# A change to a kernel

A Trainium2 kernel in raw Bass. Each change is traced through the code before it is run; then its result is given, and at the end why.

## The inputs

The reference program's inputs, by name, type and shape:

~~~text
x: float32 [64, 128, 64]
adj: float32 [64, 128, 128]
L0_gnn_W1: float32 [150, 64]
L0_gnn_b1: float32 [64]
L0_gnn_W2: float32 [64, 64]
L0_gnn_b2: float32 [64]
L1_gnn_weight: float32 [4, 1, 64, 64]
L1_gnn_bias: float32 [1, 1, 64]
~~~

## The kernel

This version passes the check below. Parts that the changes do not touch are left out, as marked.

~~~python
import numpy as np
import concourse.bass as bass
from concourse import mybir
from contextlib import ExitStack
B, N, F = 64, 128, 64
W = N + F
NRBF = 150
LOG2 = float(np.log(2.0))
EPS = 1e-5
TILES = N // 2
OCT = 8
OCTETS = TILES // OCT
# ... lines 13 to 17 left out
GROUPS = B // 8
# ... lines 19 to 27 left out
for n, (first, size) in enumerate(SETS):
# ... lines 29 to 32 left out
    for lev in levels:
        live = sum(c > 2 * lev for c in caps)
        LEVELS.append((n, lev, live, ITEMS))
        ITEMS += live
    SET_END.append(ITEMS)
# ... lines 38 to 54 left out
def runs_of_block(bk):
    lo, hi = OCT * STARTS[bk], OCT * (STARTS[bk] + SIZES[bk])
    out = []
    for n, lev, live, at in LEVELS:
# ... lines 59 to 64 left out
        else:
            out.append((a, 1, b - a, tile, lev))
# ... lines 67 to 70 left out
for bk in range(NBLK):
    want = sorted({(2 * lev // 8, tile) for _, n, live, first, lev0 in runs_of_block(bk)
                   for lev in range(lev0, lev0 + n) for tile in range(first, first + live)})
    for k, tile in want:
        team = next(m for m in TEAMS if tile in m)
        for j in range(k + 1):
            if (team, j) not in ROUNDS:
                ROUNDS.append((team, j))
    NEEDED.append(max(ROUNDS.index((next(m for m in TEAMS if tile in m), k)) for k, tile in want) + 1)
# ... lines 80 to 105 left out
KCH = 3
# ... lines 107 to 115 left out
GR = 8
DEG_STEPS = [(17, 27), (29, UNITS - 5)]
DEG_TAKEN = [27, UNITS - 4]
HG = GR // 2
LOGBUFS = 2
PIECES = [(g, 0, GR) for g in range(B // GR - 1)] + [(B // GR - 1, 0, GR // 2), (B // GR - 1, GR // 2, GR)]
# ... lines 122 to 124 left out
def runs_of_unit(q):
    out = []
    for n, lev, live, at in LEVELS:
        a, b = max(at, OCT * q), min(at + live, OCT * q + OCT)
        if a < b:
            out.append((a - OCT * q, b - a, SETS[n][0] + a - at, lev == 0))
    return out
WCOLS = [("w1f", F), ("w2bd", 2 * F), ("w1bd", 2 * F), ("b1c", 1), ("b2c", 1), ("kbias", 1), ("zeros", 64),
         ("ident", 128), ("b2row", 2 * F), ("ncap", 128), ("twice", 64)]
LALL = 4 * F + (KCH - 1) * 128 + F
# ... lines 135 to 143 left out
def build(nc, vx, at, at16, c_w, c_q, c_g, c_l, c_e, out):
# ... lines 145 to 149 left out
    with ctx:
# ... lines 151 to 159 left out
        X = sb("X", [128, B, F])
        SRTF = sb("SRTF", [128, FIX, SLOTMAX])
        SRT = sb("SRT", [128, TILES - FIX, SLOTROW])
# ... lines 163 to 185 left out
        b2rows = sb("b2rows", [BROWS, 2 * F], bf16)
# ... lines 187 to 191 left out
        wu = sb("wu", [128, 4, F])
# ... lines 193 to 196 left out
        C1 = sb("C1", [128, F])
# ... lines 198 to 208 left out
        dinv = sb("dinv", [128, B])
# ... lines 210 to 212 left out
        flag = sb("flag", [1, 1], i32)
# ... lines 214 to 217 left out
        def small(buf, k, n=1):
            piece = buf[:, 512 * k:512 * (k + n)]
            return piece.rearrange("p (n b c) -> p n b c", n=n, b=GR) if n > 1 else \
                piece.rearrange("p (b c) -> p b c", b=GR)
        ef, hf, yf = (w[:, :, :].rearrange("p k m -> p (k m)") for w in (e, h, y))
        x1s = small(hf, 0, 2)
        x1t = hf[:, 1024:2048].rearrange("p (k b i) -> p k b i", k=2, b=GR // 2)
        VCOLS = V[:, :, :].rearrange("p t w -> p (t w)")
        US = [buf.rearrange("p (b w c) -> p b w c", b=GR, w=4)
              for buf in (ef, yf, VCOLS[:, B * N + LOGBUFS * GR * N:B * N + (LOGBUFS + 2) * GR * N])]
# ... lines 228 to 231 left out
        xc2s = small(SRT[:, :, :].rearrange("p t s -> p (t s)")[:, 0:1024], 0, 2)
        sm = sb("sm", [128, 2, GR])
        vs = sb("vs", [128, 2, GR])
        lnv = sb("lnv", [128, 2, GR])
        rs = sb("rs", [128, 2, GR])
        rsq = sb("rsq", [128, GR])
# ... lines 238 to 248 left out
        wl = cl[:, 0:4 * F].rearrange("p (k m) -> p k m", k=4)
        w1bdx = cl[:, 4 * F:4 * F + (KCH - 1) * 128].rearrange("p (c m) -> p c m", c=KCH - 1)
        biasr = cl[:, 4 * F + (KCH - 1) * 128:]
# ... lines 252 to 260 left out
        LB = VCOLS[:, B * N:B * N + LOGBUFS * GR * N].rearrange("p (k m b) -> p k m b", k=LOGBUFS, b=GR)
# ... lines 262 to 268 left out
        ROWS2 = Z2[:, 512:512 + 2 * F]
        QF = PM[:, :].rearrange("p (b c) -> p b c", b=GR)
        QT = PTPf[:, :].rearrange("p (b i) -> p b i", b=GR // 2)
        QU = Z1[:, :].rearrange("p (k s m) -> p s k m", k=2, s=2)
        P2, P1, P0 = (z.rearrange("p (b c) -> p b c", b=GR) for z in (Z0[:, 0:512], Z0[:, 512:1024], Z2[:, 0:512]))
        names = """s_ptz s_blank s_ones s_mem s_pt0 s_cg s_w s_cst s_wabs s_diag s_setA s_setP s_rowA s_rowP
                   s_rank s_mask s_kt s_keyr s_krn s_rk s_sel s_idx s_rt s_xid s_x s_perm s_degr s_sqd s_sqr s_sqt s_sq
                   s_arg s_e s_z1 s_t s_h s_z2 s_y s_p s_run s_mr s_mx s_gath s_split s_parts s_ptt s_pt s_deg s_d s_di s_lts
                   s_dz s_chk s_flp s_fl s_wl s_wl2 s_ch s_gch
                   g_x g_load g_d g_split g_tr g_pt g_arg g_e g_z g_zb g_sp g_ab g_t g_l g_h g_acc g_parts
                   g_clean g_done g_root g_cut g_turn g_back""".split()
        S = {n: sem(n) for n in names}
        groups = "log fold sf vx xc1 sq1 vs1 lv1 rs1 x1 xt xte p2 s2 p1 s1".split()
        pieces = "p0 xc2 xd2 xb2 sq2 vs2 lv2 rs2 fin".split()
        halves = "u uc".split()
        AGAIN = {**{n: GROUPS for n in groups}, **{n: len(PIECES) for n in pieces},
                 **{n: 2 * GROUPS for n in halves}, "out": 16 * len(PIECES), "ch": 2 * GROUPS}
        FAST = {n: 0 for n in AGAIN}
# ... lines 287 to 308 left out
        def first_parts(eng, part, dist, square, rest, rest2):
            eng.tensor_tensor(square, dist, dist, ALU.mult)
            eng.tensor_copy(part[:, 0], dist)
            return eng.tensor_tensor(part[:, 3], dist, dist, ALU.mult)
# ... lines 313 to 321 left out
        def _(sp):
# ... lines 323 to 337 left out
            def store(T):
                for n, (g, lo, hi) in enumerate(PIECES):
                    sp.wait_ge(S["fin"], T["fin"] + n + 1)
                    graphs = slice(GR * g + lo, GR * g + hi)
                    sp.dma_start(out[graphs, :, :].rearrange("b i c -> i b c"), X[:, graphs, :])\
                        .then_inc(S["out"], 16)
            sp.wait_ge(S["s_fl"], 1)
            general = sp.value_load(flag[0:1, 0:1])
            store(FAST)
            with sp.If(general != 0):
                sp.wait_ge(S["out"], len(PIECES) * 16)
# ... lines 349 to 356 left out
                sp.wait_ge(S["out"], AGAIN["out"] + len(PIECES) * 16)
            sp.wait_ge(S["out"], len(PIECES) * 16)
        @block.scalar
        def _(act):
# ... lines 361 to 375 left out
            nc.scalar.activation(h0, t0, ACT.Ln, bias=1.0).then_inc(S["s_setA"], 1)
# ... lines 377 to 381 left out
            nc.scalar.activation(phi0, tq, ACT.Ln, bias=1.0).then_inc(S["s_setA"], 1)
# ... lines 383 to 390 left out
            def ln_z1(q, k):
                act.wait_ge(S["s_t"], q + 1)
                nc.scalar.activation(h[:, k, :], t[:, :], ACT.Ln, bias=1.0).then_inc(S["s_h"], 1)
# ... lines 394 to 413 left out
                    ln_z1(q - 1, (q - 1) % 2)
            exp_rbf(4, 0)
            exp_z1(3, 1)
            exp_z2(1, 1, wait=False)
            ln_z1(3, 1)
            exp_rbf(5, 1)
            exp_z1(4, 0)
            exp_z2(2, 0)
            ln_z1(4, 0)
            with act.Fori(3, UNITS // 2 - 1) as m:
                for k in range(2):
                    exp_rbf(2 * m + k, k)
                    exp_z1(2 * m + k - 1, 1 - k)
                    exp_z2(2 * m + k - 3, 1 - k)
                    ln_z1(2 * m + k - 1, 1 - k)
            for k in range(2):
                q = UNITS - 2 + k
                exp_rbf(q, k)
                exp_z1(q - 1, 1 - k)
                exp_z2(q - 3, 1 - k)
                ln_z1(q - 1, 1 - k)
            exp_z1(UNITS - 1, 1)
            exp_z2(UNITS - 3, 1)
# ... lines 437 to 443 stand in the diff
                    nc.scalar.activation(LB[:, g % LOGBUFS, :, :], PRODUCTS[:, :, GR * g:GR * g + GR], function)\
                        .then_inc(S["log"], 1)
                def copy_x1t(g):
                    act.wait_ge(S["xt"], T["xt"] + g + 1)
                    if g >= 2:
                        act.wait_ge(S["u"], T["u"] + 2 * g - 2)
                    nc.scalar.activation(x1t[:, g % 2, :, :], QT, ACT.Copy).then_inc(S["xte"], 1)
                def copy_terms(k):
                    g = k // 2
                    act.wait_ge(S["u"], T["u"] + k + 1)
                    if g >= len(US):
                        act.wait_ge(S["xc2"], T["xc2"] + g - len(US) + 1)
                    half = US[g % len(US)][:, HG * (k % 2):HG * (k % 2) + HG, :, :]
                    nc.scalar.activation(half.rearrange("p (s k) w c -> p s k (w c)", k=2), QU, ACT.Copy)\
                        .then_inc(S["uc"], 1)
                def squares1(g):
                    act.wait_ge(S["xc1"], T["xc1"] + g + 1)
                    if g >= 1:
                        act.wait_ge(S["vs1"], T["vs1"] + g)
                    nc.scalar.activation(sq1, xc1, ACT.Square).then_inc(S["sq1"], 1)
                def root(n, k, graphs, ready, logs_done, done):
                    act.wait_ge(S[ready], T[ready] + n + 1)
                    nc.scalar.activation(lnv[:, k, graphs], vs[:, k, graphs], ACT.Ln, bias=epsc[:, :], scale=1.0 / F)\
                        .then_inc(S[logs_done], 1)
                    act.wait_ge(S[logs_done], T[logs_done] + n + 1)
                    nc.scalar.activation(rs[:, k, graphs], lnv[:, k, graphs], ACT.Exp, scale=-0.5).then_inc(S[done], 1)
                def root1(g):
                    if g >= 1:
                        act.wait_ge(S["x1"], T["x1"] + g)
                    root(g, 0, slice(0, GR), "vs1", "lv1", "rs1")
                def root2(n):
                    if n >= 1:
                        act.wait_ge(S["fin"], T["fin"] + n)
                    root(n, 1, slice(*PIECES[n][1:]), "vs2", "lv2", "rs2")
                def squares2(n):
                    g, lo, hi = PIECES[n]
                    act.wait_ge(S["xb2"], T["xb2"] + n + 1)
                    if g >= 1 and lo == 0:
                        act.wait_ge(S["vs2"], T["vs2"] + n)
# ... lines 483 to 490 stand in the diff
                squares1(1)
                copy_x1t(0)
                root1(1)
                copy_terms(0)
                copy_terms(1)
                logs(3)
                squares1(2)
                copy_x1t(1)
# ... lines 499 to 504 stand in the diff
                        copy_terms(2 * g + 2)
                    if g + 3 < GROUPS:
                        squares1(g + 3)
                    if g + 3 < GROUPS:
                        root1(g + 3)
                    if g + 1 < GROUPS:
                        copy_terms(2 * g + 3)
                    if g + 5 < GROUPS:
                        logs(g + 5)
                    if g >= 1:
                        squares2(g - 1)
                    if g + 2 < GROUPS:
                        copy_x1t(g + 2)
                root2(GROUPS - 2)
                squares2(GROUPS - 1)
                root2(GROUPS - 1)
                squares2(GROUPS)
                root2(GROUPS)
            def degree_roots():
                act.wait_ge(S["s_d"], 2)
                nc.scalar.activation(lnd[:, :], deg[:, :], ACT.Ln).then_inc(S["s_di"], 1)
# ... lines 526 to 535 stand in the diff
                        act.wait_ge(S["g_arg"], KCH * m + c + 1)
                        nc.scalar.activation(e[:, 0, :], Z0[:, :], ACT.Exp).then_inc(S["g_e"], 1)
                    for layer in range(2):
                        act.wait_ge(S["g_ab"], 2 * m + layer + 1)
                        nc.scalar.activation(t[:, :], y[:, 0, :], ACT.Exp, scale=-1.0).then_inc(S["g_t"], 1)
                        act.wait_ge(S["g_t"], 2 * m + layer + 1)
                        nc.scalar.activation(h[:, 1, :], t[:, :], ACT.Ln, bias=1.0).then_inc(S["g_l"], 1)
                act.wait_ge(S["g_done"], 1)
                tail(AGAIN, ACT.Copy)
        @block.tensor
        def _(pe):
            def mm(o, w, r, start=True, stop=True):
                return nc.tensor.matmul(o, w, r, start=start, stop=stop)
            def keep_awake(n, bank=Z2):
                for _ in range(n):
                    mm(bank[:, 0:512], blank[:, 0:128], blank[:, :])
            def setup_rows(n):
                if n == 0:
                    pe.wait_ge(S["s_mem"], 1)
                    pe.wait_ge(S["s_w"], 16)
                else:
                    pe.wait_ge(S["s_rowA"], n)
                mm(ROWS2, nlw[:, :], w2bd, stop=False)
                last = mm(ROWS2, oner[0:1, :], b2row, start=False, stop=n == 0)
# ... lines 560 to 682 left out
                    pe.wait_ge(S["s_rowA"], 3)
                if q >= 2:
                    layer2(q - 2)
                for bk in following:
                    transpose_block(bk)
                    if STARTS[bk] == q + 1:
                        args(q + 1)
                if q == 1:
                    select_rows(0)
                for part, (begin, end) in enumerate(DEG_STEPS):
                    if begin <= q < end:
                        if part and q == begin:
                            pe.wait_ge(S["s_d"], part)
                        lo, hi = (HB * part + (q + n - begin) * HB // (end - begin) for n in range(2))
                        last = row_degrees(lo, hi)
                        if q == end - 1:
                            last.then_inc(S["s_deg"], 1)
                if q == UNITS - 1:
                    transpose_roots()
            layer2(UNITS - 2)
            pe.wait_ge(S["s_t"], UNITS)
            keep_awake(3, Z1)
            layer2(UNITS - 1)
# ... lines 706 to 711 stand in the diff
                    if g >= 1:
                        pe.wait_ge(S["sf"], T["sf"] + g)
                    for b in range(GR):
                        last = mm(QF[:, b, :], LB[:, g % LOGBUFS, :, b], twice)
                    last.then_inc(S["fold"], 1)
                def transpose_x1(g):
                    pe.wait_ge(S["x1"], T["x1"] + g + 1)
                    if g >= 1:
                        pe.wait_ge(S["xte"], T["xte"] + g)
                    pe.wait_ge(S["s_perm"], g + 1)
                    for b in range(0, GR, 2):
                        mm(QT[0:64, b // 2, :], x1s[:, g % 2, b, :], PERM[:, GR * g + b, :])
                        last = mm(QT[64:128, b // 2, :], x1s[:, g % 2, b + 1, :], PERM[:, GR * g + b + 1, :])
                    last.then_inc(S["xt"], 1)
                def weigh(k):
                    g, pairs = k // 2, HG // 2
                    pe.wait_ge(S["xte"], T["xte"] + g + 1)
                    if k >= 1:
                        pe.wait_ge(S["uc"], T["uc"] + k)
                    for s in range(pairs):
                        for a in range(2):
                            rows = slice(64 * a, 64 * a + 64)
                            last = mm(QU[:, s, a, :], x1t[rows, g % 2, pairs * (k % 2) + s, :],
                                      wu[rows, :, :].rearrange("p w c -> p (w c)"))
                    last.then_inc(S["u"], 1)
                def products(o, g, what, lo=0, hi=GR):
                    for b in range(lo, hi):
                        last = mm(o[:, b, :], LT[:, GR * g + b, :], what[:, b, :])
# ... lines 740 to 751 left out
                def product0(n):
                    g, lo, hi = PIECES[n]
                    pe.wait_ge(S["s1"], T["s1"] + g + 1)
                    if g >= 1 and lo == 0:
                        pe.wait_ge(S["xc2"], T["xc2"] + n)
                    products(P0 if lo == 0 else P2, g, s1s, lo, hi).then_inc(S["p0"], 1)
                def awake(n):
                    if first:
                        keep_awake(n, Z2[:, 512:1024])
                fold(0)
                if first:
                    flag_sum()
                awake(4)
                fold(1)
                awake(9)
                fold(2)
                awake(2)
                transpose_x1(0)
                awake(3)
                if first:
                    pe.wait_ge(S["s_wl2"], 1)
                weigh(0)
                weigh(1)
                awake(3)
# ... lines 776 to 781 stand in the diff
                        fold(3)
                    if g + 1 < GROUPS:
                        weigh(2 * g + 2)
                    if g >= 1:
                        product0(g - 1)
                    if g + 1 < GROUPS:
                        weigh(2 * g + 3)
                    product1(g)
                    if g + 2 < GROUPS:
                        transpose_x1(g + 2)
                    if g + 4 < GROUPS:
                        fold(g + 4)
                product0(GROUPS - 1)
# ... lines 795 to 803 stand in the diff
                    pe.wait_ge(S["g_split"], n + 1)
                    for r in range(OCT):
                        last = nc.tensor.transpose(PTP[0:PROWS, 128 * r:128 * r + 128], BUF[:, 0, r, :], identb)
                    last.then_inc(S["g_tr"], 1)
                    pe.wait_ge(S["g_pt"], n + 1)
                    for u in range(GSTEPS):
                        m = GSTEPS * n + u
                        pe.wait_ge(S["g_acc"], m + 1)
                        for c in range(KCH):
                            if c:
                                pe.wait_ge(S["g_e"], KCH * m + c)
                            for a in range(2):
                                last = mm(Z0[:, 512 * a:512 * a + 512], EG[0:KROWS, c, u, :],
                                          PT[0:KROWS, 0, 512 * a:512 * a + 512])
                            last.then_inc(S["g_arg"], 1)
                            pe.wait_ge(S["g_e"], KCH * m + c + 1)
                            for a in range(2):
                                last = mm(Z1[:, 512 * a:512 * a + 512], w1bd0 if c == 0 else w1bdx[:, c - 1, :], e[:, 0, 512 * a:512 * a + 512],
                                          start=c == 0, stop=c == KCH - 1)
                        last.then_inc(S["g_z"], 1)
                        pe.wait_ge(S["g_h"], m + 1)
                        for a in range(2):
                            last = mm(Z2[:, 512 * a:512 * a + 512], w2bd, h[:, 0, 512 * a:512 * a + 512])
                        last.then_inc(S["g_z"], 1)
# ... lines 828 to 834 left out
                tail(AGAIN)
        @block.vector
        def _(dve):
# ... lines 838 to 890 left out
            def make_keys():
# ... lines 892 to 895 left out
                link(V_.scalar_tensor_tensor(KEY[:, :], PM[0:64, 2 * FIX:N], -128.0, kbase, ALU.mult, ALU.add))
            def rank(r, beside=None):
# ... lines 898 to 900 left out
                if beside is not None:
# ... lines 902 to 905 left out
                if beside is not None:
                    top_slots(beside)
            def name_rows(c):
                lo, hi = 8 * KEY_CHUNKS[c][0], min(KEYS, 8 * KEY_CHUNKS[c][1])
                dve.wait_ge(S["s_rank"], 2 * KEY_CHUNKS[c][1] - 1)
                link(V_.tensor_scalar(KN[:, lo:hi], SK[:, lo:hi], 1.0 / 128, MAGIC, ALU.mult, ALU.add))
                link(V_.tensor_scalar(KN[:, lo:hi], KN[:, lo:hi], -MAGIC, 128.0, ALU.add, ALU.mult))
# ... lines 913 to 922 left out
            def permutation(g):
# ... lines 924 to 926 left out
                V_.tensor_tensor(PERM[:, GR * g:GR * g + GR, :], nodes.unsqueeze(1).broadcast_to([128, GR, N]),
                                 rid[:, GR * g:GR * g + GR].unsqueeze(2).broadcast_to([128, GR, N]), ALU.is_equal)\
# ... lines 929 to 950 left out
            def degrees(part):
# ... lines 952 to 956 left out
                link(V_.tensor_tensor(deg[:, c], PM[:, c], pos[:, c], ALU.mult))
# ... lines 958 to 973 left out
            def monomial_weights():
                V_.tensor_scalar(wu[:, 3, :], wl[:, 3, :], -4.0, None, ALU.mult)
                V_.scalar_tensor_tensor(wu[:, 2, :], wl[:, 3, :], 6.0, wl[:, 2, :], ALU.mult, ALU.add)
                V_.scalar_tensor_tensor(wu[:, 1, :], wl[:, 2, :], 4.0, wl[:, 1, :], ALU.mult, ALU.add)
                link(V_.tensor_tensor(wu[:, 0, :], wl[:, 0, :], wl[:, 1, :], ALU.add))
                V_.tensor_scalar(wu[:, 2, :], wu[:, 2, :], 2.0, None, ALU.mult)
                V_.scalar_tensor_tensor(wu[:, 1, :], wl[:, 3, :], -9.0, wu[:, 1, :], ALU.mult, ALU.subtract)
# ... lines 981 to 983 left out
            def centred_weights():
                halves = wu[:, :, :]
                V_.tensor_reduce(biasm[:, :], biasr[:, :], AX.X, ALU.add)
                link(V_.tensor_reduce(wm[:, :], halves, AX.X, ALU.add))
                V_.scalar_tensor_tensor(biasr[:, :], biasm[:, :].broadcast_to([128, F]), -1.0 / F, biasr[:, :],
                                        ALU.mult, ALU.add)
                link(V_.scalar_tensor_tensor(halves, wm[:, :].unsqueeze(2).broadcast_to([128, 4, F]), -1.0 / F, halves,
                                             ALU.mult, ALU.add))
# ... lines 992 to 998 left out
            def check_inputs():
# ... lines 1000 to 1003 left out
                V_.tensor_scalar(flagc[0:64, 1:2], flagc[0:64, 1:2], -1.0, float(N * N), ALU.mult, ALU.add)
                link(V_.tensor_scalar(zsum[:, :], zsum[:, :], float(N), None, ALU.is_ge))
                V_.tensor_reduce(zc[0:64, 3:4], zsum[:, :], AX.X, ALU.add)
                link(V_.scalar_tensor_tensor(zc[:, 0:1], b1c, -1.0, b1c, ALU.mult, ALU.max))
# ... lines 1008 to 1011 left out
                link(V_.scalar_tensor_tensor(flagc[:, 5:6], zc[:, 3:4], ISOLATED, flagc[:, 3:4], ALU.mult, ALU.add))
# ... lines 1013 to 1023 left out
            V_.scalar_tensor_tensor(w1abs, w1bd0, -1.0, w1bd0, ALU.mult, ALU.max).then_inc(S["s_wabs"], 1)
# ... lines 1025 to 1049 left out
            for q in range(UNITS):
# ... lines 1051 to 1089 left out
                for n, (r, live, tile, fresh) in enumerate(runs):
                    src = y[:, q % 2, 128 * r:128 * (r + live)].rearrange("p (t m) -> p t m", m=128)
                    dst = PR[:, tile:tile + live, :]
                    if not fresh:
                        past, unit = max(touched[tile:tile + live])
                        if unit < q:
                            dve.wait_ge(S["s_p"], q)
                        else:
                            dve.wait_ge(S["s_run"], past)
                    if fresh:
                        ins = V_.tensor_scalar(dst, src, 1.0, None, ALU.add)
                    else:
                        ins = V_.scalar_tensor_tensor(dst, src, 1.0, dst, ALU.add, ALU.mult)
                    if n + 1 < len(runs):
                        runs_done += 1
                        ins.then_inc(S["s_run"], 1)
                    else:
                        ins.then_inc(S["s_p"], 1)
                    touched[tile:tile + live] = live * [(runs_done, q)]
                for n in range(len(SETS)):
                    if OCT * q < SET_END[n] <= OCT * q + OCT:
                        products_check(n)
            dve.wait_ge(S["s_dz"], DZ_ALL)
            V_.tensor_tensor(flagc[:, 7:8], flagc[:, 5:6], okc[:, len(SETS) - 1:], ALU.subtract)\
                .then_inc(S["s_chk"], 1)
            roots_by_graph()
# ... lines 1116 to 1121 stand in the diff
                def then(ins):
                    steps[0] += 1
                    ins.then_inc(S["ch"], 1)
                    dve.wait_ge(S["ch"], T["ch"] + steps[0])
                def add_counts(g):
                    dve.wait_ge(S["fold"], T["fold"] + g + 1)
                    if g >= 1:
                        dve.wait_ge(S["xc1"], T["xc1"] + g)
                    V_.tensor_tensor(v, QF, C1[:, :].unsqueeze(1).broadcast_to(wide), ALU.add).then_inc(S["sf"], 1)
                def times_x(g):
                    dve.wait_ge(S["sf"], T["sf"] + g + 1)
                    V_.tensor_tensor(v, v, X[:, GR * g:GR * g + GR, :], ALU.mult).then_inc(S["vx"], 1)
                def centre(g):
                    dve.wait_ge(S["vx"], T["vx"] + g + 1)
                    if g >= 1:
                        dve.wait_ge(S["x1"], T["x1"] + g)
                    then(V_.tensor_reduce(sm[:, 0, :], v, AX.X, ALU.add))
                    V_.scalar_tensor_tensor(xc1, sm[:, 0, :].unsqueeze(2).broadcast_to(wide), -1.0 / F, v,
                                            ALU.mult, ALU.add).then_inc(S["xc1"], 1)
                def variance1(g):
                    dve.wait_ge(S["sq1"], T["sq1"] + g + 1)
                    V_.tensor_reduce(vs[:, 0, :], sq1, AX.X, ALU.add).then_inc(S["vs1"], 1)
                def scale1(g):
                    dve.wait_ge(S["rs1"], T["rs1"] + g + 1)
                    then(V_.tensor_tensor(rsq[:, :], rs[:, 0, :], sq[:, GR * g:GR * g + GR], ALU.mult))
                    if g >= 2:
                        dve.wait_ge(S["xt"], T["xt"] + g - 1)
                    V_.tensor_tensor(x1s[:, g % 2, :, :], xc1, rsq[:, :].unsqueeze(2).broadcast_to(wide), ALU.mult)\
                        .then_inc(S["x1"], 1)
                def take_s2(g):
                    dve.wait_ge(S["p2"], T["p2"] + g + 1)
                    V_.tensor_tensor(s2s, P2, US[g % len(US)][:, :, 2, :], ALU.add).then_inc(S["s2"], 1)
                def take_s1(g):
                    dve.wait_ge(S["p1"], T["p1"] + g + 1)
                    V_.tensor_tensor(s1s, P1, US[g % len(US)][:, :, 1, :], ALU.add).then_inc(S["s1"], 1)
                def take_result(n):
                    g, lo, hi = PIECES[n]
                    dve.wait_ge(S["p0"], T["p0"] + n + 1)
                    if g >= 2 and lo == 0:
# ... lines 1161 to 1166 stand in the diff
                    V_.tensor_reduce(vs[:, 1, lo:hi], sq2[:, lo:hi, :], AX.X, ALU.add).then_inc(S["vs2"], 1)
                def finish(n):
                    g, lo, hi = PIECES[n]
                    dve.wait_ge(S["rs2"], T["rs2"] + n + 1)
                    dve.wait_ge(S["fin"], T["fin"] + n)
                    V_.tensor_tensor(X[:, GR * g + lo:GR * g + hi, :], xc2s[:, g % 2, lo:hi, :],
                                     rs[:, 1, lo:hi].unsqueeze(2).broadcast_to([128, hi - lo, F]), ALU.mult)\
                        .then_inc(S["fin"], 1)
                add_counts(0)
                if first:
                    read_flag()
                times_x(0)
                centre(0)
                add_counts(1)
                variance1(0)
                scale1(0)
                centre(1)
                add_counts(2)
                variance1(1)
# ... lines 1186 to 1191 stand in the diff
                    if g == 0:
                        variance1(2)
                        scale1(2)
                        add_counts(3)
                    if g + 3 < GROUPS:
                        centre(g + 3)
                    if g >= 1:
                        take_result(g - 1)
                    if g + 3 < GROUPS:
                        variance1(g + 3)
                    take_s1(g)
                    if g + 3 < GROUPS:
                        scale1(g + 3)
# ... lines 1205 to 1221 stand in the diff
                dve.wait_ge(S["g_clean"], 1)
                V_.memset(PR[:, :, :], 0.0).then_inc(S["g_acc"], 1)
                with dve.Fori(0, OCTETS) as o:
                    with dve.Fori(0, GBLK) as c:
                        n = GBLK * o + c
                        dve.wait_ge(S["g_load"], 32 * o + 32)
                        rows = VG.rearrange("p r (c u s) -> p c u r s", c=GBLK, u=UB)
                        V_.tensor_copy(D[:, 0:BI, :].rearrange("p (u r) s -> p u r s", u=UB), rows[:, c])\
                            .then_inc(S["g_d"], 1)
                        dve.wait_ge(S["g_tr"], n + 1)
                        V_.tensor_copy(PT[0:PROWS, 0, :], PTP[0:PROWS, :]).then_inc(S["g_pt"], 1)
                        with dve.Fori(0, GSTEPS) as u:
                            m = GSTEPS * n + u
                            for layer, (z, bias) in enumerate(((Z1, b1c), (Z2, b2p[:, :]))):
                                dve.wait_ge(S["g_z"], 2 * m + layer + 1)
                                V_.tensor_scalar(junk[:, :], z[:, :], bias, None, ALU.add)\
                                    .then_inc(S["g_zb"], 1)
                                dve.wait_ge(S["g_zb"], 2 * m + layer + 1)
                                V_.scalar_tensor_tensor(y[:, 0, :], junk[:, :], -1.0, junk[:, :], ALU.mult, ALU.max)\
                                    .then_inc(S["g_ab"], 1)
                                dve.wait_ge(S["g_l"], 2 * m + layer + 1)
                                V_.scalar_tensor_tensor(h[:, 0, :], junk[:, :], 0.0, h[:, 1, :], ALU.max, ALU.add)\
                                    .then_inc(S["g_sp"], 1)
# ... lines 1245 to 1252 left out
                for g in range(GROUPS):
                    last = V_.tensor_copy(PERM[:, GR * g:GR * g + GR, :],
                                          ident.unsqueeze(1).broadcast_to([128, GR, N]))
                last.then_inc(S["s_perm"], 1)
                dve.wait_ge(S["s_perm"], GROUPS + 1)
                for n in range(LTB):
# ... lines 1259 to 1261 left out
                    V_.tensor_tensor(LT[:, c, :], turned, pos[:, c].unsqueeze(2).broadcast_to([128, 4, 128]), ALU.mult)\
# ... lines 1263 to 1270 left out
                tail(AGAIN)
        @block.gpsimd
        def _(pool):
# ... lines 1274 to 1304 left out
            def diagonal():
                pool.wait_ge(S["s_setA"], 6)
                G.tensor_tensor(diag[:, :], ident[0:64, 0:64], phi0[0:64, :].broadcast_to([64, 64]), ALU.mult)\
# ... lines 1308 to 1317 left out
            def divide_columns(part):
                pool.wait_ge(S["s_d"], part + 1)
                for b in range(HB * part, HB * part + HB, 4):
                    G.tensor_tensor(LT[:, b:b + 4, :], LT[:, b:b + 4, :],
                                    rdeg[:, b:b + 4].unsqueeze(2).broadcast_to([128, 4, N]), ALU.mult)\
                        .then_inc(S["s_lts"], 1)
            def block(bk):
                link(gather(pool, G, bk))
                if bk == NBLK - 1:
                    G.sem_inc(S["s_gath"], 1)
                split(bk)
            diagonal()
            block(1)
            gather_rows(3, 16)
            block(4)
            gather_rows(16, 24)
            block(5)
            gather_rows(24, 32)
            block(6)
            gather_rows(32, 40)
            block(7)
            gather_rows(40, 52)
            block(8)
            gather_rows(52, TILES)
            divide_columns(0)
            block(9)
# ... lines 1344 to 1350 stand in the diff
                def by_degree(n):
                    g, lo, hi = PIECES[n]
                    pool.wait_ge(S["xc2"], T["xc2"] + n + 1)
                    if n == 0:
                        pool.wait_ge(S["s_di"], 2)
                    G.tensor_tensor(xc2s[:, g % 2, lo:hi, :], xc2s[:, g % 2, lo:hi, :],
                                    dinv[:, GR * g + lo:GR * g + hi].unsqueeze(2).broadcast_to([128, hi - lo, F]),
                                    ALU.mult).then_inc(S["xd2"], 1)
                def add_bias(n):
                    g, lo, hi = PIECES[n]
                    pool.wait_ge(S["xd2"], T["xd2"] + n + 1)
                    G.tensor_tensor(xc2s[:, g % 2, lo:hi, :], xc2s[:, g % 2, lo:hi, :],
                                    biasr.unsqueeze(1).broadcast_to([128, hi - lo, F]), ALU.add).then_inc(S["xb2"], 1)
                def finish(n):
                    g, lo, hi = PIECES[n]
                    pool.wait_ge(S["rs2"], T["rs2"] + n + 1)
                    G.tensor_tensor(X[:, GR * g + lo:GR * g + hi, :], xc2s[:, g % 2, lo:hi, :],
                                    rs[:, 1, lo:hi].unsqueeze(2).broadcast_to([128, hi - lo, F]), ALU.mult)\
                        .then_inc(S["fin"], 1)
# ... lines 1370 to 1375 stand in the diff
                        finish(g - 2)
                    if g >= 1:
# ... lines 1378 to 1393 stand in the diff
                    views = block_views(0, UB, 0)
                    first_parts(G, *views).then_inc(S["g_parts"], 1)
                    pool.wait_ge(S["g_parts"], 2 * n + 1)
                    second_parts(G, *views).then_inc(S["g_parts"], 1)
                    pool.wait_ge(S["g_parts"], 2 * n + 2)
                    third_parts(G, *views).then_inc(S["g_split"], 1)
                pool.wait_ge(S["s_d"], 2)
                G.tensor_tensor(sq[:, :], deg[:, :], phalf[:, :], ALU.pow).then_inc(S["g_root"], 1)
                for n in range(LTB):
                    c = slice(4 * n, 4 * n + 4)
                    if n:
                        pool.wait_ge(S["g_back"], 2 * n)
                    G.tensor_tensor(LT[:, c, :], LT[:, c, :], pos[:, c].unsqueeze(2).broadcast_to([128, 4, 128]), ALU.mult)\
                        .then_inc(S["g_cut"], 1)
                    pool.wait_ge(S["g_back"], 2 * n + 1)
                    ie = junk[:, 0:512].rearrange("p (g i) -> p g i", g=4)
                    link(G.tensor_tensor(ie, ident.unsqueeze(1).broadcast_to([128, 4, 128]),
                                         iso[:, c].unsqueeze(2).broadcast_to([128, 4, 128]), ALU.mult))
                    G.tensor_tensor(LT[:, c, :], LT[:, c, :], ie, ALU.add).then_inc(S["g_cut"], 1)
                pool.wait_ge(S["g_done"], 1)
                tail(AGAIN)
def _bf16_bits(a):
    b = np.ascontiguousarray(a, np.float32).view(np.uint32).astype(np.uint64)
    return ((b + 0x7fff + ((b >> 16) & 1)) >> 16).astype(np.uint16)
def _tables(W1, b1, W2, b2, WL, biasL):
# ... lines 1419 to 1425 left out
    rest = np.broadcast_to((-0.1 * k.astype(np.float64) ** 2)[:, None, None, :], (KCH + 1, UB, 2, 64)).copy()
# ... lines 1427 to 1436 left out
    for a in range(2):
# ... lines 1438 to 1446 left out
        for n in range(4):
            cl[half, F * n:F * n + F] = WL[n, 0]
        for c in range(1, KCH):
            m = min(64, NRBF - 64 * c)
            cl[64 * a:64 * a + m, 4 * F + 128 * c - 128:4 * F + 128 * c][:, half] = W1[64 * c:64 * c + m]
# ... lines 1452 to 1454 left out
    cl[:, 4 * F + (KCH - 1) * 128:] = np.reshape(biasL, (1, F))
# ... lines 1456 to 1459 left out
def kernel(x, adj, L0_gnn_W1, L0_gnn_b1, L0_gnn_W2, L0_gnn_b2, L1_gnn_weight, L1_gnn_bias):
# ... lines 1461 to 1469 left out
    for name, a in (("vx", np.concatenate([adj, x], axis=2)), ("at", turned),
# ... lines 1471 to 1474 left out
        args.append(nc.dram_tensor(f"in_{name}", a.shape, mybir.dt.from_np(a.dtype), kind="ExternalInput").ap())
    out = nc.dram_tensor("out_y", (B, N, F), mybir.dt.float32, kind="ExternalOutput").ap()
# ... lines 1477 to 1479 left out
~~~

## The check

Each version is built for the chip and then run in the instruction-level simulator with its race detector on. The run must end, and the outputs must be finite and agree with the reference within bounds. A version can fail by a data race, a semaphore race, a deadlock, NaN or inf, wrong values, a read of memory that it has not written, or a refusal by the build. The simulator fills memory that was never written with NaN and refuses most reads of bytes that still belong to an earlier tile. The race detector takes semaphore waits and drains, with what follows from them, as order. Queue order serves between TensorE's matmuls and transposes, except in the row-tile case below; on another engine it does not order a compute instruction's write after an earlier compute instruction's read, whatever the distance. It also counts as data races, when nothing orders them, two engines on one PSUM bank and 32-partition quadrant, reads included; two matmuls from different row tiles of one tiling mode into one bank and quadrant; and two Pool instructions in which different Q7 cores both read or both write the same 16 partitions, the cores being counted from each operand's start partition. A wait on an engine's compute instruction covers its earlier compute instructions. Most reads of SBUF or PSUM bytes last written under another tensor's name are refused, padding included.

## Change 1, to the kernel above

~~~diff
--- before.py
+++ after.py
@@ -437,7 +437,8 @@
             ln_z1(UNITS - 1, 1)
             exp_z2(UNITS - 2, 0, z=Z0)
             exp_z2(UNITS - 1, 1)
-            def tail(T, function, before_roots=None):
+            verdict = []
+            def tail(T, function, first=False):
                 def logs(g):
                     if g >= LOGBUFS:
                         act.wait_ge(S["fold"], T["fold"] + g - LOGBUFS + 1)
@@ -483,8 +484,8 @@
                     nc.scalar.activation(sq2[:, lo:hi, :], xc2s[:, g % 2, lo:hi, :], ACT.Square).then_inc(S["sq2"], 1)
                 for g in range(2):
                     logs(g)
-                if before_roots is not None:
-                    before_roots()
+                if first:
+                    degree_roots()
                 squares1(0)
                 root1(0)
                 logs(2)
@@ -499,6 +500,9 @@
                 root1(2)
                 logs(4)
                 for g in range(GROUPS):
+                    if first and g == GROUPS - 1:
+                        act.wait_ge(S["s_fl"], 1)
+                        verdict.append(act.value_load(flag[0:1, 0:1]))
                     if g >= 2:
                         root2(g - 2)
                     if g + 1 < GROUPS:
@@ -526,10 +530,8 @@
                 act.wait_ge(S["s_di"], 1)
                 nc.scalar.activation(dinv[:, :], lnd[:, :], ACT.Exp, scale=-0.5).then_inc(S["s_di"], 1)
             act.wait_ge(S["s_p"], UNITS)
-            tail(FAST, ACT.Ln, degree_roots)
-            act.wait_ge(S["s_fl"], 1)
-            general = act.value_load(flag[0:1, 0:1])
-            with act.If(general != 0):
+            tail(FAST, ACT.Ln, first=True)
+            with act.If(verdict[0] != 0):
                 act.wait_ge(S["fin"], len(PIECES))
                 with act.Fori(0, OCTETS * GBLK * GSTEPS) as m:
                     for c in range(KCH):
@@ -706,6 +708,7 @@
             def flag_sum():
                 pe.wait_ge(S["s_chk"], 1)
                 mm(Z0[0:1, 0:1], flagc[:, 7:8], onec[:, :]).then_inc(S["s_flp"], 1)
+            verdict = []
             def tail(T, first=False):
                 def fold(g):
                     pe.wait_ge(S["log"], T["log"] + g + 1)
@@ -776,6 +779,9 @@
                 if first:
                     pe.wait_ge(S["s_fl"], 1)
                 for g in range(GROUPS):
+                    if first and g == GROUPS - 1:
+                        pe.wait_ge(S["s_fl"], 1)
+                        verdict.append(pe.value_load(flag[0:1, 0:1]))
                     product2(g)
                     if g == 0:
                         transpose_x1(1)
@@ -795,9 +801,7 @@
                 product0(GROUPS)
             keep_awake(8, Z1)
             tail(FAST, first=True)
-            pe.wait_ge(S["s_fl"], 1)
-            general = pe.value_load(flag[0:1, 0:1])
-            with pe.If(general != 0):
+            with pe.If(verdict[0] != 0):
                 pe.wait_ge(S["fin"], len(PIECES))
                 pe.wait_ge(S["g_x"], 32)
                 with pe.Fori(0, OCTETS * GBLK) as n:
@@ -1116,6 +1120,7 @@
             def read_flag():
                 dve.wait_ge(S["s_flp"], 1)
                 V_.tensor_copy(flag[:, :], Z0[0:1, 0:1]).then_inc(S["s_fl"], 1)
+            verdict = []
             def tail(T, first=False):
                 wide = [128, GR, F]
                 steps = [0]
@@ -1161,6 +1166,18 @@
                         dve.wait_ge(S["fin"], T["fin"] + g - 1)
                     V_.tensor_tensor(xc2s[:, g % 2, lo:hi, :], (P0 if lo == 0 else P2)[:, lo:hi, :],
                                      US[g % len(US)][:, lo:hi, 0, :], ALU.add).then_inc(S["xc2"], 1)
+                def by_degree(n):
+                    g, lo, hi = PIECES[n]
+                    dve.wait_ge(S["xc2"], T["xc2"] + n + 1)
+                    V_.tensor_tensor(xc2s[:, g % 2, lo:hi, :], xc2s[:, g % 2, lo:hi, :],
+                                     dinv[:, GR * g + lo:GR * g + hi].unsqueeze(2).broadcast_to([128, hi - lo, F]),
+                                     ALU.mult).then_inc(S["xd2"], 1)
+                def add_bias(n):
+                    g, lo, hi = PIECES[n]
+                    dve.wait_ge(S["xd2"], T["xd2"] + n + 1)
+                    V_.tensor_tensor(xc2s[:, g % 2, lo:hi, :], xc2s[:, g % 2, lo:hi, :],
+                                     biasr.unsqueeze(1).broadcast_to([128, hi - lo, F]), ALU.add)\
+                        .then_inc(S["xb2"], 1)
                 def variance2(n):
                     _, lo, hi = PIECES[n]
                     dve.wait_ge(S["sq2"], T["sq2"] + n + 1)
@@ -1186,6 +1203,9 @@
                 scale1(1)
                 centre(2)
                 for g in range(GROUPS):
+                    if first and g == GROUPS - 1:
+                        dve.wait_ge(S["s_fl"], 1)
+                        verdict.append(dve.value_load(flag[0:1, 0:1]))
                     if 1 <= g < GROUPS - 3:
                         add_counts(g + 3)
                     take_s2(g)
@@ -1205,17 +1225,20 @@
                     if g >= 1:
                         variance2(g - 1)
                 take_result(GROUPS - 1)
+                by_degree(GROUPS - 1)
                 take_result(GROUPS)
+                add_bias(GROUPS - 1)
+                by_degree(GROUPS)
+                add_bias(GROUPS)
                 variance2(GROUPS - 1)
                 finish(GROUPS - 1)
                 variance2(GROUPS)
                 finish(GROUPS)
             dve.wait_ge(S["s_sq"], 1)
+            dve.wait_ge(S["s_di"], 2)
             dve.wait_ge(S["s_x"], 16 * (1 + 2 * (TILES - FIX)))
             tail(FAST, first=True)
-            dve.wait_ge(S["s_fl"], 1)
-            general = dve.value_load(flag[0:1, 0:1])
-            with dve.If(general != 0):
+            with dve.If(verdict[0] != 0):
                 dve.wait_ge(S["fin"], len(PIECES))
                 V_.memset(PT[0:ONES, :, :], 0.0)
                 V_.memset(PT[ONES:KROWS, :, :], 1.0).then_inc(S["g_clean"], 1)
@@ -1344,7 +1367,8 @@
             pool.wait_ge(S["s_degr"], 1)
             G.tensor_tensor(sqd[:, :], degr[:, :], phalf[:, :], ALU.pow).then_inc(S["s_sqd"], 1)
             divide_columns(1)
-            def tail(T):
+            verdict = []
+            def tail(T, first=False):
                 def times_x(g):
                     pool.wait_ge(S["sf"], T["sf"] + g + 1)
                     G.tensor_tensor(v, v, X[:, GR * g:GR * g + GR, :], ALU.mult).then_inc(S["vx"], 1)
@@ -1370,6 +1394,9 @@
                 times_x(1)
                 times_x(2)
                 for g in range(GROUPS):
+                    if first and g == GROUPS - 1:
+                        pool.wait_ge(S["s_fl"], 1)
+                        verdict.append(pool.value_load(flag[0:1, 0:1]))
                     if g + 3 < GROUPS:
                         times_x(g + 3)
                     if g >= 2:
@@ -1378,16 +1405,10 @@
                         by_degree(g - 1)
                         add_bias(g - 1)
                 finish(GROUPS - 2)
-                by_degree(GROUPS - 1)
-                add_bias(GROUPS - 1)
-                by_degree(GROUPS)
-                add_bias(GROUPS)
             pool.wait_ge(S["s_x"], 16 * (1 + 2 * (TILES - FIX)))
             pool.wait_ge(S["s_wl2"], 1)
-            tail(FAST)
-            pool.wait_ge(S["s_fl"], 1)
-            general = pool.value_load(flag[0:1, 0:1])
-            with pool.If(general != 0):
+            tail(FAST, first=True)
+            with pool.If(verdict[0] != 0):
                 pool.wait_ge(S["fin"], len(PIECES))
                 with pool.Fori(0, OCTETS * GBLK) as n:
                     pool.wait_ge(S["g_d"], n + 1)
~~~

### Trace

1. The diff by hunk.
 - ACT: `verdict = []`; `tail` takes `first` in place of `before_roots`; `degree_roots()` is called under `if first`; at g == 7 a wait on `s_fl` and a `value_load` of `flag`; the branch tests `verdict[0]`.
 - PE: the same list, wait and load at g == 7, and the same branch test.
 - DVE: the list; new `by_degree` and `add_bias` (xc2s, dinv, biasr; semaphores xc2, xd2, xb2); the load at g == 7; the calls after the loop; a wait `s_di` >= 2 before the tail; the branch test.
 - Pool: the list, the `first` parameter and the load at g == 7; the calls for pieces 7 and 8 are removed; the branch test.

2. Names on ACT. `degree_roots` is defined after `tail` but before `tail(FAST, ACT.Ln, first=True)`, and a closure looks it up at the call. `tail(AGAIN, ACT.Copy)` leaves `first` False, so no second load is emitted and the roots are not redone. The order logs(0), logs(1), degree_roots, squares1(0) is unchanged.

3. Is the early load of `flag` safe? The only printed writer is `V_.tensor_copy(flag[:, :], Z0[0:1, 0:1]).then_inc(S["s_fl"], 1)` in `read_flag`, called after add_counts(0). Each load follows a wait on `s_fl` >= 1 on its own engine, DVE included. Nothing in the printed code writes flag again. Between load and branch the tails are straight code unrolled in Python, with no register loop, so the loaded value stays usable. Each engine appends exactly once, because g == 7 occurs once with `first` True.

4. Can the waits on `s_fl` block? read_flag needs `s_flp`, which PE gives after fold(0), and that needs logs(0) and `s_chk`. DVE gives `s_chk` before its tail. Pool reaches g == 7 far later, and PE already waited for `s_fl` before g == 0. No cycle runs through these loads.

5. The new wait `dve.wait_ge(S["s_di"], 2)` stands before the DVE tail. Does ACT need the DVE tail to reach it? ACT waits on `s_p` >= UNITS, given by the DVE unit loop; logs(0) and logs(1) skip the fold wait because g < LOGBUFS = 2; degree_roots waits on `s_d` >= 2. The code that increments `s_d` is left out, but DEG_TAKEN = [27, UNITS - 4] places it within the units, and Pool's `divide_columns(1)` waits on the same count before its tail. The two roots then bring s_di to 1 and 2. Nothing here needs DVE's tail, so the wait ends, and it orders ACT's write of dinv before the DVE reads.

6. PIECES has 9 entries: n = 0..6 whole groups, n = 7 is (7,0,4), n = 8 is (7,4,8). The Pool loop does by_degree and add_bias for g - 1 = 0..6. DVE now does 7 and 8. Each of xd2 and xb2 therefore still gets 9 increments per tail, 7 from Pool and 2 from DVE, matching AGAIN's len(PIECES).

7. Two engines now increment xd2. Could DVE's by_degree(7) come before Pool's by_degree(6), so that Pool's add_bias(6), waiting on xd2 >= 7, passes on the wrong increment? DVE at g == 7 ends with `variance2(g - 1)`, which is variance2(6) and waits on sq2 >= 7. ACT's squares2(6) gives that, after waiting on xb2 >= 7. The seventh xb2 comes from Pool's add_bias(6), which is itself behind its wait on xd2 >= 7. Only after variance2(6)'s wait does DVE issue take_result(7) and by_degree(7). All seven Pool increments and that wait are past, so xd2 goes 7, 8, 9 in order.

8. The same question for xb2: squares2(6)'s wait at 7 has passed before DVE's eighth increment, by the same chain. squares2(7) waits on 8 and squares2(8) on 9; both come from DVE in queue order, add_bias(7) then add_bias(8).

9. Across the tails: Pool's first AGAIN increment of xd2 comes after `pool.wait_ge(S["fin"], len(PIECES))`. fin = 9 comes from DVE's finish(8), which is after its add_bias waits. FAST waits at 8 and 9 cannot be met by AGAIN increments. In AGAIN the thresholds are 9 + n + 1 and step 7's chain repeats with the offset.

10. Run the DVE ending. take_result(7) waits on p0 >= 8, and its guard `g >= 2 and lo == 0` waits on fin >= 6, so Pool's finish(5) has released xc2s[:, 1]. It writes graphs 0:4 and xc2 becomes 8. by_degree(7) waits on xc2 >= 8, so the read in place follows a completed write. take_result(8) writes graphs 4:8 of slot 1, which are disjoint from 0:4; fin >= 6 already covers their old readers.

11. add_bias(7) waits on xd2 >= 8, so by_degree(7)'s read and write are complete. by_degree(8) waits on xc2 >= 9 and add_bias(8) on xd2 >= 9. The Trainium skill warns that the DRAIN does not make a Vector read after a write safe without a semaphore; every dependent pair here has its wait. Pool's finish(6) reads xc2s[:, 0], the other slot, and so does not meet these writes.

12. Who orders biasr for DVE? It is written in DVE's `centred_weights`, followed by a linked operation; the body of `link` is left out. A printed chain also covers it: PE waits on `s_wl2` before weigh(0), then product2 leads to p2, which take_s2(0) on DVE waits for. Pool's old reads rested on the same `s_wl2`. So biasr is complete before add_bias(7).

13. Operands: xc2s, dinv and biasr are SBUF, full 128 partitions starting at 0, broadcast along free dimensions as on Pool. The two SBUF inputs share a start quadrant, so the Trainium skill's hang condition for Vector instructions does not arise. The arithmetic order, product with dinv and then the bias, is kept.

14. Ending for a cycle: variance2(7) needs sq2 >= 8, which needs xb2 = 8, issued earlier on DVE. ACT before it: root2(6) needs vs2 >= 7, done by variance2(6), and fin >= 6. root2(7) needs vs2 >= 8 and fin >= 7, the latter from Pool's finish(6), which needs only rs2 >= 7. DVE's finish(7) then needs rs2 >= 8 and fin >= 7. squares2(8) follows root2(7) and needs xb2 = 9, already issued. variance2(8), root2(8) with fin >= 8, and finish(8) follow. PE's product0(8) has lo = 4 and so no xc2 wait; take_result(8) gets p0 = 9 without waiting for add_bias(7). The chain ends.

15. Forecast: no fault is found. The riskiest new access is the shared counting of xd2 and xb2 by Pool and DVE; `variance2(GROUPS - 2)`'s wait on sq2 at the end of the g == 7 trip closes it. dinv is closed by the new wait on s_di. The version is expected to pass.

Verdict before the run: it passes the check (chance of passing: 91 in 100).

### Result

The version passed the check. It also gave the right result on a Trainium2 chip.

## Why change 1 passed

A near version failed with a semaphore race:

~~~text
SemaphoreRace: Activation (I-619) waits for semaphore $201 t_xb2 >= 8, which can be met by Pool (I-5346) (incremented it to 8) and also by DVE (I-4537) (incremented it to 9): on hardware the wait may pass after either.
~~~

From that version to this one (the hunks that bear on the fault; 12 others are left out):

~~~diff
--- before.py
+++ after.py
@@ -1220,4 +1228,5 @@
                 by_degree(GROUPS - 1)
                 take_result(GROUPS)
+                add_bias(GROUPS - 1)
                 by_degree(GROUPS)
                 add_bias(GROUPS)
@@ -1395,11 +1406,8 @@
                         add_bias(g - 1)
                 finish(GROUPS - 2)
-                add_bias(GROUPS - 1)
             pool.wait_ge(S["s_x"], 16 * (1 + 2 * (TILES - FIX)))
             pool.wait_ge(S["s_wl2"], 1)
-            tail(FAST)
-            pool.wait_ge(S["s_fl"], 1)
-            general = pool.value_load(flag[0:1, 0:1])
-            with pool.If(general != 0):
+            tail(FAST, first=True)
+            with pool.If(verdict[0] != 0):
                 pool.wait_ge(S["fin"], len(PIECES))
                 with pool.Fori(0, OCTETS * GBLK) as n:
~~~

The rule comes from the message: a semaphore race exists when a wait can be met by one engine's increment and also, in its place, by another engine's, and nothing orders the two. The easiest place to break is `xb2`, now counted by both Pool and DVE.

In the near version Pool kept `add_bias(GROUPS - 1)` while DVE did `add_bias(GROUPS)`. Pool's waited only for `xd2` >= 8, DVE's only for `xd2` >= 9. Neither waited for the other, so with `xb2` at 7 either could make it 8. ACT's `squares2(7)` waits for `xb2` >= 8 and could then read piece 7 before its bias was added. The message names this: Pool to 8, DVE to 9.

Of the lines that differ, two move `add_bias(GROUPS - 1)` from Pool to DVE, ahead of `add_bias(GROUPS)`; the other printed ones concern the load of `flag`. Counts 8 and 9 now both come from one in-order queue, each add behind its own `xd2` wait.

The handover from Pool is closed by DVE's `variance2(6)` in the last loop trip. It waits for `sq2` >= 7, which follows `squares2(6)`, which waits for `xb2` >= 7; Pool's seventh `xb2` follows its wait for `xd2` >= 7. So all seven Pool increments of both semaphores precede DVE's first. The new `s_di` wait orders `dinv` for DVE.

The trace in hindsight. The forecast was right. One step overstates its ground: step 12 calls its chain printed, but the increment of `s_wl2` and the body of `product2` are left out. Steps 7 and 8 decided it: they asked whether DVE's increments of `xd2` and `xb2` could come before Pool's seventh, and followed `variance2(6)`, `sq2`, `squares2(6)` and `xb2` back to Pool's `add_bias(6)`. Recounted, 7 Pool and 2 DVE increments make 9. Step 8 also states that counts 8 and 9 both come from DVE in queue order, which is exactly what the near version lacked.

Step 5 rested on left-out code for the increments of `s_d`, and step 12 on the left-out body of `link` and on that partly left-out chain. The pass settles both doubts for the simulator; the chip run gave the right result.

To carry over. When the last pieces of a counted stage move to another engine, check that the new engine's first increment is ordered after the old engine's final one, or after each wait that the old engine's increments are to meet. Check also that the remaining counts are not split between two unordered queues where a wait can be met by only some of them.
